# Masked cross-attention and a gated feed-forward with table-decoded weights

A Trainium2 kernel in raw Bass, and a series of changes to it. Each change is traced through the code, then its result is given.

The kernel runs cross-attention over 16 batches, each in 16 steps of four sub-steps, and then a gated feed-forward over groups of 512 rows of `xmid`. The tensor engine forms scores in `ps_s` for the row maxima and in `ps_t` for the exponentials, sums values in `ps_o`, and fits side jobs into `ps_j`: projections, transposes of the maxima, and weight decoding from one-hot indices. The vector engine takes maxima, cuts q and k into bfloat16 parts and builds the one-hots, while the scalar engine does exponentials, roundings and copies out of PSUM. The sync and gpsimd engines move data with DMA, and gpsimd also masks the context and casts the indices. Order between engines is kept by cumulative semaphore counts written by hand, most of them derived from the batch, the step or the `JOBS` list.

## The inputs

The reference program's inputs, by name, type and shape:

~~~text
x: float32 [16, 256, 512]
ctx_2048: float32 [16, 256, 512]
mask_Bx1x2048_fk1: float32 [16, 1, 512]
L0_xattn_Wq: float32 [256, 256]
L0_xattn_bq: float32 [256]
L0_xattn_Wk: float32 [256, 256]
L0_xattn_bk: float32 [256]
L0_xattn_Wv: float32 [256, 256]
L0_xattn_bv: float32 [256]
L0_ffn_lut: float32 [16]
L0_ffn_gate_idx: int32 [1376, 512]
L0_ffn_up_idx: int32 [1376, 512]
L0_ffn_down_idx: int32 [512, 1376]
~~~

## The kernel

This version passes the check below. Parts that the changes do not touch are left out, as marked.

~~~python
from contextlib import ExitStack
import concourse.bass as bass
from concourse import mybir
ALU = mybir.AluOpType
ACT = mybir.ActivationFunctionType
X = mybir.AxisListType.X
F32 = mybir.dt.float32
F16 = mybir.dt.float16
BF16 = mybir.dt.bfloat16
I32 = mybir.dt.int32
U32 = mybir.dt.uint32
P = 128
B, C, T = 16, 256, 512
H, D = 16, 16
INTER, LUT = 1376, 16
KT = T // P
IT = -(-INTER // P)
ILAST = INTER - (IT - 1) * P
GATE0, UP0, DOWN0 = 0, KT * INTER, 2 * KT * INTER
WCOLS = DOWN0 + IT * T
WB = WCOLS // B
CH = WB // 4
Q = 32
LQ = LUT // 4
NEG = 1.0e6
EPS = 1e-5
SLOTS = 6
QPART = (0, 0, 1, 0, 2, 1)
KPART = (0, 1, 0, 2, 0, 1)
MROW = SLOTS * D
XROW = MROW + SLOTS
SROWS = XROW + 2
DW = D + 1
GT = 512
GTT = GT // P
JOBS = {0: ["L0"], 1: ["L1"], 2: ["L2"], 3: ["T", "v"], 4: ["q"], 5: ["k"], 6: ["L3"], 7: ["T"],
        8: ["L4"], 9: ["L5"], 10: ["L6"], 11: ["T", "v"], 12: ["q"], 13: ["k"], 14: ["L7"], 15: ["T"]}
SBANKS = 3
STEPS = 16
ORDER = [(g, name) for g in range(STEPS) for name in JOBS[g]]
LAST_ORDER = [(g, name) for g, name in ORDER if name[0] == "L" or (name == "T" and g < 15)]
NJ = len(ORDER)
AHEAD = 5
FIRST = ["q", "k", "v", "q", "k", "v", "T"]
PER = {c: sum(name[0] == c for _, name in ORDER) for c in "LqkvT"}
def max_bank(m):
    return m % (4 * H) % SBANKS
def max_bank_before(m):
    return next(k for k in range(m - 1, -99, -1) if max_bank(k) == max_bank(m))
def wait(eng, sem, value):
    if not (isinstance(value, int) and value <= 0):
        eng.wait_ge(sem, value)
def settle(eng, sem):
    eng.sem_inc(sem, 1)
def batches(eng, body):
    body(0, 0)
    body(1, 1)
    with eng.Fori(1, B // 2 - 1) as pair:
        body(pair * 2, 0)
        body(pair * 2 + 1, 1)
    body(B - 2, 0, load=False)
    body(B - 1, 1, load=False, last=True)
def jobs_of(last):
    return LAST_ORDER if last else ORDER
def ordinal(b, k, last=False):
    if k < 0 and isinstance(b, int) and b == 0:
        return FIRST[k], FIRST[:len(FIRST) + k + 1].count(FIRST[k])
    order, back = (ORDER, b - 1) if k < 0 else (jobs_of(last), b)
    kind = order[k][1][0]
    here = sum(name[0] == kind for _, name in order[:k % len(order) + 1])
    return kind, FIRST.count(kind) + PER[kind] * back + here
def build(nc, x, ctx, mask, wq, bq, wk, bk, wv, bv, lut, idx, out):
    xmid = nc.dram_tensor("xmid", [B, C, T], F32, kind="Internal").ap()
    mask_rows = nc.dram_tensor("mask_rows", [B, 2, SLOTS, T], BF16, kind="Internal").ap()
    den_rows = nc.dram_tensor("den_rows", [2, H // 2, T], F32, kind="Internal").ap()
    with ExitStack() as keep:
        w_hi = keep.enter_context(nc.sbuf_tensor("w_hi", [P, WCOLS], F16))
        w_lo = keep.enter_context(nc.sbuf_tensor("w_lo", [P, WCOLS], F16))
        scales = keep.enter_context(nc.sbuf_tensor("scales", [P, 4], F32))
        ident16 = keep.enter_context(nc.sbuf_tensor("ident16", [P, P], F16))
# ... lines 81 to 85 left out
def attention(nc, st, x, ctx, mask, wq, bq, wk, bk, wv, bv, lut, idx, xmid, mask_rows, den_rows,
              w_hi, w_lo, scales, ident16):
    def sb(name, shape, dt=F32):
        return st.enter_context(nc.sbuf_tensor(name, shape, dt))
    def sem(name):
        return st.enter_context(nc.semaphore(name))
# ... lines 92 to 135 left out
    ps_s = st.enter_context(nc.psum_tensor("ps_s", [P, SBANKS, 512], F32))
    ps_t = st.enter_context(nc.psum_tensor("ps_t", [P, 2, 512], F32))
    ps_o = st.enter_context(nc.psum_tensor("ps_o", [P, 512], F32))
    ps_j = st.enter_context(nc.psum_tensor("ps_j", [P, 2, 512], F32))
# ... lines 140 to 180 left out
    NSTACK = 16 * (2 * SLOTS + 2)
    def jobs_through(b, k):
        return len(FIRST) + NJ * b + k + 1
    with nc.Block() as block:
        @block.sync
        def _(sp):
            def load_inputs(b, par):
                sp.dma_start(x_in[:], x[bass.ds(b, 1), :, :].rearrange("o (t p) f -> p (o t) f", p=P)).then_inc(inp, 16)
                sp.dma_start(c_in[:], ctx[bass.ds(b, 1), :, :].rearrange("o (t p) f -> p (o t) f", p=P)).then_inc(inp, 16)
                sp.dma_start(mb[:, par, :], mask[bass.ds(b, 1), 0, :].to_broadcast([P, T])).then_inc(inp, 16)
                with nc.allow_non_contiguous_dma("512 mask values, positions to the partitions"):
                    sp.dma_start(mcol[:, par, :], mask[bass.ds(b, 1), 0, :].rearrange("o (j p) -> p (o j)", p=P)
                                 ).then_inc(inp, 16)
            def stack(b, half, readers):
                sp.wait_ge(parts_rdy, b * 4 + 2 * half + 2)
                settle(sp, settled)
                wait(sp, t_done, readers)
                for slot in range(SLOTS):
                    for dst, src, part in ((qs, qp, QPART[slot]), (ks, kp, KPART[slot])):
                        sp.dma_start(dst[slot * D:(slot + 1) * D, half, :, :],
                                     src[:, part, :]).then_inc(stack_in[half], 16)
                for side, dst in ((0, qs), (1, ks)):
                    rows = mask_rows[bass.ds(b, 1), side, :, :].rearrange("o s t -> (o s) t")
                    sp.dma_start(dst[MROW:XROW, half, :, :],
                                 rows.unsqueeze(1).to_broadcast([SLOTS, 8, T])).then_inc(stack_in[half], 16)
            def gather(b, s):
                if isinstance(b, int) and 4 * b + s == 0:
                    return
                half, g2 = ((s - 1) % 4) // 2, (s - 1) % 2
                sp.wait_ge(o_rdy, b * 4 + s)
                settle(sp, settled)
                wait(sp, res_rdy, b * 2 + (-2, -1, -1, 0)[s])
                for i in range(4):
                    sp.dma_start(num[64 * g2 + 16 * i:64 * g2 + 16 * i + 16, half, :],
                                 o_sb[32 * i:32 * i + 16, g2, :]).then_inc(gathered[g2], 16)
                sp.dma_start(den[32 * g2:32 * g2 + 32, half, :], o_sb[D:P:32, g2, :]).then_inc(gathered[g2], 16)
            def max_rows(n, half, g2):
                sp.wait_ge(emptied["T"], n + 1)
                for part in range(2):
                    sp.dma_start(qs[XROW + part:XROW + part + 1, half, 4 * g2:4 * g2 + 4, :],
                                 mt[:, g2, part, :]).then_inc(max_in, 16)
            def load_indices(b, c):
                if not (isinstance(b, int) and b == 0 and c == 0):
                    sp.wait_ge(idxf_rdy, b * 4 + c)
                    settle(sp, settled)
                sp.dma_start(idx_in[:], idx[bass.ds(b, 1), c, :, :, :].rearrange("o p g n -> p (o g) n")
                             ).then_inc(idx_sem, 16)
            load_inputs(0, 0)
            sp.dma_start(num[0:B, 0, :], mask.rearrange("b o t -> b (o t)")).then_inc(mask_in, 16)
            for dst, src in ((wq_sb, wq), (wk_sb, wk), (wv_sb, wv)):
                sp.dma_start(dst[:], src.rearrange("(k p) o -> p k o", p=P)).then_inc(const_in, 16)
            sp.dma_start(b_sb[:, 0:2], bq).then_inc(const_in, 16)
            sp.dma_start(b_sb[:, 2:4], bk).then_inc(const_in, 16)
            sp.dma_start(bv_b[:], bv.to_broadcast([P, C])).then_inc(const_in, 16)
            sp.dma_start(lut_b[:, 0, :], lut.to_broadcast([P, LUT])).then_inc(small_in, 16)
            with nc.allow_non_contiguous_dma("every fourth entry of the table"):
                for a in range(4):
                    sp.dma_start(lut_q[Q * a:Q * a + Q, 0, :], lut[:, a:LUT:4].to_broadcast([Q, LQ])
                                 ).then_inc(small_in, 16)
            load_indices(0, 0)
            for side in range(2):
                sp.wait_ge(mparts_rdy, side + 1)
                for slot in range(SLOTS):
                    part = (QPART, KPART)[side][slot]
                    src = o_sb[0:B, side, :] if part < 2 else xr[0:B, :]
                    at = part if part < 2 else side
                    sp.dma_start(mask_rows[:, side, slot, :],
                                 src.bitcast(BF16)[:, at * T:(at + 1) * T]).then_inc(mrow_out, 16)
            sp.wait_ge(mem_rdy, 1)
            sp.wait_ge(mrow_out, 2 * 16 * SLOTS)
            stack(0, 0, 0)
            sp.wait_ge(xn_rdy, 1)
            sp.wait_ge(cm_rdy, 1)
            load_inputs(1, 1)
            max_rows(0, 0, 0)
            load_indices(0, 1)
            load_indices(0, 2)
            def body(b, par, load=True, last=False):
                load_indices(b, 3)
                stack(b, 1, b * 64)
                gather(b, 0)
                max_rows(b * 4 + 1, 0, 1)
                if not last:
                    load_indices(b + 1, 0)
                gather(b, 1)
                max_rows(b * 4 + 2, 1, 0)
                if load:
                    sp.wait_ge(xn_rdy, b + 2)
                    settle(sp, settled)
                    sp.wait_ge(cm_rdy, b + 2)
                    settle(sp, settled)
                    sp.wait_ge(emptied["v"], b * 2 + 2)
                    settle(sp, settled)
                    sp.wait_ge(emptied["k"], b * 2 + 2)
                    settle(sp, settled)
                    load_inputs(b + 2, par)
                if not last:
                    stack(b + 1, 0, b * 64 + 32)
                gather(b, 2)
                if not last:
                    load_indices(b + 1, 1)
                max_rows(b * 4 + 3, 1, 1)
                gather(b, 3)
                if not last:
                    load_indices(b + 1, 2)
                    max_rows(b * 4 + 4, 0, 0)
            batches(sp, body)
            gather(B, 0)
        @block.gpsimd
        def _(pool):
            pool.memset(ident[:], 0.0).then_inc(ident_rdy, 1)
# ... lines 292 to 294 left out
            def mask_context(b, par, jobs):
                pool.wait_ge(inp, (b + 1) * 64)
                wait(pool, job_done, jobs)
                for t in range(2):
                    ins = pool.tensor_tensor(cm[:, t, :], c_in[:, t, :], mb[:, par, :], ALU.mult)
                ins.then_inc(cm_rdy, 1)
            def inv_std(b):
                pool.wait_ge(var_rdy, b + 1)
                pool.tensor_tensor(rstd[:], ve[:], mhalf[:], ALU.pow).then_inc(rstd_rdy, 1)
            def cast_indices(b, c):
                pool.wait_ge(idx_sem, (b * 4 + (c + 1)) * 16)
                wait(pool, hot_rdy, b * 4 + (c - 1))
                settle(pool, settled)
                pool.tensor_copy(idxf[:, c % 2, :, :], idx_in[:]).then_inc(idxf_rdy, 1)
            pool.wait_ge(half_rdy, 1)
            mask_context(0, 0, 0)
            inv_std(0)
            for c in range(3):
                cast_indices(0, c)
            def finish(b, half):
                u = b * 2 + half
                pool.wait_ge(rden_rdy, u + 1)
                settle(pool, settled)
                pool.dma_start(den_rows[half, :, :].rearrange("h (c t) -> (h c) t", t=64),
                               rden[:, half, :]).then_inc(bounce, 16)
                wait(pool, stored, u * 16)
                settle(pool, settled)
                pool.dma_start(xr[:], x[bass.ds(b, 1), half * P:(half + 1) * P, :]
                               .rearrange("o p f -> (o p) f")).then_inc(rb_in, 16)
                pool.wait_ge(bounce, (u + 1) * 16)
                settle(pool, settled)
                pool.dma_start(rb[:], den_rows[half, :, :].unsqueeze(1).to_broadcast([8, D, T])
                               ).then_inc(rb_in, 16)
# ... lines 328 to 333 left out
                pool.wait_ge(sum_rdy, u + 1)
                settle(pool, settled)
                pool.dma_start(xmid[bass.ds(b, 1), half * P:(half + 1) * P, :].rearrange("o p f -> (o p) f"),
                               xr[:]).then_inc(stored, 16)
            def load_tm(b, par):
                m8 = mask[bass.ds(b, 1), 0, :].rearrange("o (c t) -> o c t", t=64)
                pool.dma_start(tm[:, par, :], m8.to_broadcast([8, 8, 64])).then_inc(tm_in, 16)
            def body(b, par, load=True, last=False):
                if not last:
                    mask_context(b + 1, 1 - par, jobs_through(b, -1))
                    inv_std(b + 1)
                cast_indices(b, 3)
                load_tm(b, par)
                if not last:
                    cast_indices(b + 1, 0)
                if not (isinstance(b, int) and b == 0):
                    finish(b - 1, 1)
                if not last:
                    for c in range(1, 3):
                        cast_indices(b + 1, c)
                finish(b, 0)
            pool.wait_ge(mrow_out, 2 * 16 * SLOTS)
# ... lines 356 to 359 left out
        def _(act):
            def round_part(b, half, which, part):
                parts = (qp, kp)[which]
                if part == 0:
                    act.wait_ge(emptied["qk"[which]], b * 2 + (half + 1))
                    if half == 0:
                        wait(act, stack_in[1], b * NSTACK)
                    else:
                        act.wait_ge(stack_in[0], (b + 1) * NSTACK)
                else:
                    act.wait_ge(rest_rdy, b * 4 + (2 * half + which + 1))
                act.activation(parts[:, part, :], (full, rest)[part][:], ACT.Copy).then_inc(rounded, 1)
            def take_out(n, p2, before):
                act.wait_ge(pv_done, n * 4 + 4)
                wait(act, gathered[p2], before * GATHER)
                act.activation(o_sb[:, p2, :], ps_o[:], ACT.Copy).then_inc(o_rdy, 1)
            for half in range(2):
                for which in range(2):
                    for part in range(2):
                        round_part(0, half, which, part)
            def body(b, par, load=True, last=False):
                order = jobs_of(last)
                for g in range(STEPS):
                    for i in range(4):
                        m = 4 * g + i
                        act.wait_ge(t_done, b * 64 + (m + 1))
                        if i == 0:
                            wait(act, pv_done, b * 16 + (g - 1))
                        act.activation(probs[:, g % 2, i, :], ps_t[:, m % 2, :], ACT.Exp,
                                       scale=0.25).then_inc(exp_done, 1)
                        for gk, name in order:
                            if gk == g - 1 and name in "qk" and i % 2 == 0:
                                round_part(b + 1, g // 8, "qk".index(name), i // 2)
                        s = g // 4
                        if g % 4 == 0 and i == 1 and not (isinstance(b, int) and b == 0 and s == 0):
                            take_out(b * 4 + (s - 1), (s - 1) % 2, b * 2 + (-1, 0, 0, 1)[s])
                    for k, (gk, name) in enumerate(order):
                        if gk == g and name[0] == "L":
                            c, part = int(name[1]) // 2, int(name[1]) % 2
                            act.wait_ge(job_done, jobs_through(b, k))
                            w = (w_hi, w_lo)[part]
                            act.activation(w[:, bass.ds(b * WB + c * CH, CH)], ps_j[:, k % 2, 0:CH],
                                           ACT.Copy).then_inc(emptied["L"], 1)
            act.wait_ge(mem_rdy, 1)
            act.wait_ge(mrow_out, 2 * 16 * SLOTS)
            batches(act, body)
            take_out(4 * B - 1, 1, 2 * B - 1)
        @block.vector
        def _(dve):
            class Chain:
                base, per, b, k = 0, 0, 0, 0
            def link(ins):
                Chain.k += 1
                ins.then_inc(dv, 1)
                dve.wait_ge(dv, Chain.b * Chain.per + (Chain.base + Chain.k))
            dve.memset(mhalf[:], -0.5).then_inc(half_rdy, 1)
            def norm_stats(b):
                dve.wait_ge(inp, (b + 1) * 64)
                for t in range(2):
                    ins = dve.bn_stats(stats[:, t, :], x_in[:, t, :])
                link(ins)
                settle(dve, settled)
                for t in range(2):
                    ins = dve.bn_aggr(mv[:, t, :], stats[:, t, :])
                link(ins)
                dve.tensor_scalar(ve[:], mv[:, :, 1], EPS, None, ALU.add).then_inc(var_rdy, 1)
            def normalise(b, jobs):
                dve.wait_ge(rstd_rdy, b + 1)
                wait(dve, job_done, jobs)
                for t in range(2):
                    ins = dve.tensor_scalar(xn[:, t, :], x_in[:, t, :], mv[:, t, 0:1], rstd[:, t:t + 1],
                                            ALU.subtract, ALU.mult)
                ins.then_inc(xn_rdy, 1)
            def cut(parts, stage, cuts):
                if stage == 1:
                    dve.wait_ge(rounded, cuts * 2 + 1)
                    dve.tensor_tensor(rest[:], full[:], parts[:, 0, :], ALU.subtract).then_inc(rest_rdy, 1)
                if stage == 3:
                    dve.wait_ge(rounded, cuts * 2 + 2)
                    dve.tensor_tensor(parts[:, 2, :], rest[:], parts[:, 1, :], ALU.subtract
                                      ).then_inc(parts_rdy, 1)
            def take_q(b, par, half, job, slot):
                dve.wait_ge(job_done, job)
                dve.scalar_tensor_tensor(out=full[:], in0=ps_j[:, slot, :], scalar=b_sb[:, half:half + 1],
                                         in1=mb[:, par, :], op0=ALU.add, op1=ALU.mult).then_inc(emptied["q"], 1)
            def take_k(b, par, half, job, slot):
                dve.wait_ge(job_done, job)
                dve.scalar_tensor_tensor(out=full[:], in0=mb[:, par, :], scalar=b_sb[:, 2 + half:3 + half],
                                         in1=ps_j[:, slot, :], op0=ALU.mult, op1=ALU.add
                                         ).then_inc(emptied["k"], 1)
            def take_v(b, par, half, job, slot, j):
                if j == 0:
                    dve.wait_ge(job_done, job)
                    wait(dve, pv_done, (b - 1) * 16)
                ins = dve.scalar_tensor_tensor(
                    out=vt[:, par, half, j, :, 0:D],
                    in0=bv_b[:, half * P:(half + 1) * P].rearrange("p (h d) -> p h d", d=D),
                    scalar=mcol[:, par, j:j + 1],
                    in1=ps_j[:, slot, j * P:(j + 1) * P].rearrange("p (h d) -> p h d", d=D),
                    op0=ALU.mult, op1=ALU.add)
                if j == 3:
                    ins.then_inc(emptied["v"], 1)
            def take_max(n, g2, job, slot):
                dve.wait_ge(job_done, job)
                wait(dve, max_in, (n - 1) * 32)
                link(dve.tensor_scalar(mt[:, g2, 0, :], ps_j[0:16, slot, 0:P], -1.0, None, ALU.mult))
                dve.scalar_tensor_tensor(out=mt[:, g2, 1, :], in0=ps_j[0:16, slot, 0:P], scalar=-1.0,
                                         in1=mt[:, g2, 0, :], op0=ALU.mult, op1=ALU.subtract
                                         ).then_inc(emptied["T"], 1)
            def maxima(b, hb, i):
                m = 4 * hb + i
                dve.wait_ge(s_done, b * 64 + (m + 1))
                col = 4 * (hb % 4) + i
                dve.tensor_reduce(mx[:, (hb // 4) % 2, col:col + 1], ps_s[:, max_bank(m), :], X,
                                  ALU.max).then_inc(mx_done, 1)
            def hot(b, c, job, t):
                if t == 0:
                    dve.wait_ge(idxf_rdy, b * 4 + (c + 1))
                    wait(dve, job_done, job)
                ins = dve.tensor_scalar(onehot[:, c % 2, t, :, :], idxf[:, c % 2, :, :], entry[:, t:t + 1], None,
                                        ALU.is_equal)
                if t == LQ - 1:
                    ins.then_inc(hot_rdy, 1)
            def masked_inverse(b, par, half):
                u = b * 2 + half
                for p2 in range(2):
                    dve.wait_ge(gathered[p2], (u + 1) * GATHER)
                dve.wait_ge(tm_in, (b + 1) * 16)
                link(dve.reciprocal(rden[:, half, :], den[:, half, :]))
                wait(dve, bounce, (u - 1) * 16)
                dve.tensor_tensor(rden[:, half, :], rden[:, half, :], tm[:, par, :], ALU.mult
                                  ).then_inc(rden_rdy, 1)
# ... lines 492 to 544 left out
            for half in range(2):
                take_q(0, 0, half, 3 * half + 1, (3 * half + 1) % 2)
                for stage in range(4):
                    cut(qp, stage, 2 * half)
                take_k(0, 0, half, 3 * half + 2, (3 * half + 2) % 2)
                for stage in range(4):
                    cut(kp, stage, 2 * half + 1)
                for j in range(4):
                    take_v(0, 0, half, 3 * half + 3, (3 * half + 3) % 2, j)
                if half == 0:
                    prepare_table()
            for h in range(AHEAD):
                for i in range(4):
                    maxima(0, h, i)
                if h == 3:
                    take_max(0, 0, 7, 1)
            for c in range(2):
                for t in range(LQ):
                    hot(0, c, 0, t)
            Chain.base, Chain.per, Chain.k = Chain.k, LINKS, 0
            def body(b, par, load=True, last=False):
                order = jobs_of(last)
                Chain.b, Chain.k = b, 0
                last_of = {name: jobs_through(b, k) for k, (_, name) in enumerate(order)}
                for g in range(STEPS):
                    hb = g + AHEAD
                    for i in range(4):
                        if hb < H or not last:
                            maxima(b, hb, i)
                        for k, (gk, name) in enumerate(order):
                            if gk == g and name == "T" and i == 0:
                                take_max(b * 4 + (g // 4 + 1), (g // 4 + 1) % 2, jobs_through(b, k), k % 2)
                            if gk == g - 1 and name == "q":
                                cut(qp, i, b * 4 + (4 + 2 * (g // 8)))
                            if gk == g - 1 and name == "k":
                                cut(kp, i, b * 4 + (5 + 2 * (g // 8)))
                            if gk == g - 1 and name == "v" and i < 2:
                                for j in (2 * i, 2 * i + 1):
                                    take_v(b + 1, 1 - par, g // 8, jobs_through(b, k), k % 2, j)
                    for at, c, job in ((3, 2, "L1"), (7, 3, "L3"), (11, 0, "L5"), (15, 1, "L7")):
                        if g == at and (at < 8 or not last):
                            for t in range(LQ):
                                hot(b + at // 8, c, last_of[job], t)
                    for k, (gk, name) in enumerate(order):
                        if gk != g:
                            continue
                        job, half = jobs_through(b, k), g // 8
                        if name == "q":
                            take_q(b + 1, 1 - par, half, job, k % 2)
                        if name == "k":
                            take_k(b + 1, 1 - par, half, job, k % 2)
                    if g == 0 and not last:
                        norm_stats(b + 1)
                    if g == 2 and not last:
                        normalise(b + 1, jobs_through(b, -1))
                    if g == 6 and not (isinstance(b, int) and b == 0):
                        masked_inverse(b - 1, 1 - par, 1)
                    if g == 13:
                        masked_inverse(b, par, 0)
                if isinstance(b, int) and b == 0:
                    Chain.base -= LINKS - Chain.k
            batches(dve, body)
            Chain.base, Chain.b = Chain.base + LINKS * (B - 1) + Chain.k, 0
            Chain.k = 0
            masked_inverse(B - 1, 1, 1)
        @block.tensor
        def _(pe):
            def job_matmuls(b, name, g, slot):
                todo = []
                half = g // 8
                cols = slice(half * P, (half + 1) * P)
                if name in "qk":
                    w, src = (wq_sb, xn) if name == "q" else (wk_sb, cm)
                    for t in range(2):
                        todo.append((ps_j[:, slot, :], w[:, t, cols], src[:, t, :], t == 0, t == 1))
# ... lines 620 to 631 left out
            def run(todo, count):
                for _ in range(min(count, len(todo))):
                    dst, lhs, rhs, start, stop = todo.pop(0)
                    ins = pe.matmul(dst, lhs, rhs, start=start, stop=stop)
                    if not todo:
                        ins.then_inc(job_done, 1)
            def scores_for_max(b, hb, i):
                half, h = (hb // 8) % 2, hb % 8
                m = 4 * hb + i
                wait(pe, mx_done, b * 64 + (max_bank_before(m) + 1))
                pe.matmul(ps_s[:, max_bank(m), :], qs[0:XROW, half, h, i * P:(i + 1) * P],
                          ks[0:XROW, half, h, :], start=True, stop=True).then_inc(s_done, 1)
            def turn_max(n2, slot):
                pe.transpose(ps_j[0:16, slot, 0:P], mx[:, n2, :], ident[:]).then_inc(job_done, 1)
            def before_job(b, k, last, name):
                kind, through = ordinal(b, k - 2, last)
                pe.wait_ge(emptied[kind], through)
                if name == "q":
                    pe.wait_ge(xn_rdy, b + 2)
                if name in "kv":
                    pe.wait_ge(cm_rdy, b + 2)
                if name[0] == "L":
                    pe.wait_ge(hot_rdy, b * 4 + (int(name[1]) // 2 + 1))
            def values(b, par, g):
                s, j = g // 4, g % 4
                half, h0 = s // 2, 4 * (s % 2)
                pe.wait_ge(exp_done, b * 64 + (4 * g + 4))
                if j == 0:
                    wait(pe, o_rdy, b * 4 + s)
                if g % 8 == 0:
                    pe.wait_ge(emptied["v"], b * 2 + (half + 1))
                for i in range(4):
                    ins = pe.matmul(ps_o[32 * i:32 * i + DW, :], vt[:, par, half, j, h0 + i, :],
                                    probs[:, g % 2, i, :], start=(j == 0), stop=(j == 3))
                ins.then_inc(pv_done, 1)
# ... lines 667 to 683 left out
            def body(b, par, load=True, last=False):
                order = jobs_of(last)
                for g in range(STEPS):
                    s, j = g // 4, g % 4
                    half, h0 = s // 2, 4 * (s % 2)
                    hb = g + AHEAD
                    more = hb < H or not last
                    if hb == 8:
                        pe.wait_ge(stack_in[1], (b + 1) * NSTACK)
                    if hb == 16 and more:
                        pe.wait_ge(stack_in[0], (b + 2) * NSTACK)
                    todo, mine = [], [(k, name) for k, (gk, name) in enumerate(order) if gk == g]
                    first = 2 if len(mine) > 1 else 0
                    for i in range(4):
                        m = 4 * g + i
                        if more and j == 0:
                            for ahead in ((0, 1, 2), (3,), (), ())[i]:
                                scores_for_max(b, hb, ahead)
                        if j == 0 and i == 0:
                            pe.wait_ge(max_in, (b * 4 + (s + 1)) * 32)
                        wait(pe, exp_done, b * 64 + (m - 1))
                        pe.matmul(ps_t[:, m % 2, :], ks[0:SROWS, half, h0 + i, j * P:(j + 1) * P],
                                  qs[0:SROWS, half, h0 + i, :], start=True, stop=True).then_inc(t_done, 1)
                        if more and j > 0:
                            scores_for_max(b, hb, i)
                        for k, name in mine:
                            if name == "T":
                                if i == 1:
                                    before_job(b, k, last, name)
                                    pe.wait_ge(mx_done, (b * 4 + (s + 2)) * 16)
                                    turn_max((s + 1) % 2, k % 2)
                            elif i >= first:
                                if i == first:
                                    before_job(b, k, last, name)
                                    todo = job_matmuls(b, name, g, k % 2)
                                    total = len(todo)
                                unit = 4 if name[0] == "L" else 1
                                share = lambda q: q * total // (4 - first) // unit * unit
                                run(todo, share(i + 1 - first) - share(i - first))
                        if i == 0:
                            if g > 0:
                                values(b, par, g - 1)
                            elif not (isinstance(b, int) and b == 0):
                                values(b - 1, 1 - par, STEPS - 1)
            batches(pe, body)
            values(B - 1, 1, STEPS - 1)
GATHER = 16 * 5
LINKS = 2 + 4 + 2
def ffn(nc, st, xmid, out, w_hi, w_lo, scales, ident16):
    def sb(name, shape, dt=F32):
        return st.enter_context(nc.sbuf_tensor(name, shape, dt))
    def sem(name):
        return st.enter_context(nc.semaphore(name))
    NG = B * C // GT
# ... lines 738 to 750 left out
    ps_g = st.enter_context(nc.psum_tensor("ps_g", [P, 2, 512], F32))
    ps_u = st.enter_context(nc.psum_tensor("ps_u", [P, 2, 512], F32))
    ps_d = st.enter_context(nc.psum_tensor("ps_d", [P, 2, 512], F32))
    ps_x = st.enter_context(nc.psum_tensor("ps_x", [P, 2, 1024], F16))
# ... lines 755 to 772 left out
    def width(i):
        return P if i < IT - 1 else ILAST
    def groups(eng, body):
        body(0, 0)
        body(1, 1)
        with eng.Fori(1, NG // 2 - 1) as pair:
            body(pair * 2, 0)
            body(pair * 2 + 1, 1)
        body(NG - 2, 0)
        body(NG - 1, 1, last=True)
    per_group = GT // C
    rows = lambda a, n: a[bass.ds(n * per_group, per_group), :, :].rearrange("b (t p) f -> p (b t) f", p=P)
    with nc.Block() as block:
        @block.sync
        def _(sp):
            sp.dma_start(xg[:, 0, :, :], rows(xmid, 0)).then_inc(x_sem, 16)
            def body(n, par, last=False):
                if not last:
                    wait(sp, res_rdy, n * GTT)
                    settle(sp, settled)
                    sp.wait_ge(xs_rdy, (n + 1) * GTT)
                    settle(sp, settled)
                    sp.dma_start(xg[:, 1 - par, :, :], rows(xmid, n + 1)).then_inc(x_sem, 16)
                for t in range(GTT):
                    sp.wait_ge(res_rdy, n * GTT + (t + 1))
                    settle(sp, settled)
                    b, r = n * per_group + t // 2, (t % 2) * P
                    sp.dma_start(out[bass.ds(b, 1), r:r + P, :].rearrange("o p f -> (o p) f"),
                                 res[:, t % 2, :]).then_inc(stored[t % 2], 16)
# ... lines 802 to 805 left out
        def _(pool):
            pool.memset(mhalf[:], -0.5).then_inc(half_rdy, 1)
            pool.wait_ge(half_rdy, 1)
            def inv_std(n):
                pool.wait_ge(var_rdy, n + 1)
                pool.tensor_tensor(rstd[:], ve[:], mhalf[:], ALU.pow).then_inc(rstd_rdy, 1)
            inv_std(0)
            def body(n, par, last=False):
                if not last:
                    inv_std(n + 1)
            groups(pool, body)
        @block.scalar
        def _(act):
            def take_turned(n, par):
                for t in range(GTT):
                    act.wait_ge(turned, n * GTT + (t + 1))
                    act.activation(xt[:, par, :, :, t * P:(t + 1) * P],
                                   ps_x[:, t % 2, :].rearrange("p (a k t) -> p a k t", a=2, k=KT),
                                   ACT.Copy).then_inc(xt_rdy, 1)
            take_turned(0, 0)
            def body(n, par, last=False):
                for i in range(IT):
                    w = width(i)
                    act.wait_ge(gate_done, n * IT + (i + 1))
                    wait(act, h_rdy, n * IT + (i - 1))
                    act.activation(sil[0:w, i % 2, :], ps_g[0:w, i % 2, :], ACT.Silu,
                                   scale=scales[0:w, 0:1]).then_inc(sil_rdy, 1)
                if not last:
                    take_turned(n + 1, 1 - par)
            groups(act, body)
        @block.vector
        def _(dve):
# ... lines 838 to 849 left out
            def parts(n, par):
                dve.wait_ge(rstd_rdy, n + 1)
                wait(dve, turned, n * GTT)
                for t in range(GTT):
                    dve.tensor_scalar(xs[:, t % 2, :], xg[:, par, t, :], mv[:, t, 0:1], rstd[:, t:t + 1],
                                      ALU.subtract, ALU.mult).then_inc(xs_rdy, 1)
                    dve.wait_ge(xs_rdy, n * GTT + (t + 1))
                    dve.tensor_copy(xh[:, t, 0, :], xs[:, t % 2, :]).then_inc(xh_rdy, 1)
                    dve.wait_ge(xh_rdy, (n * GTT + t) * 2 + 1)
                    dve.tensor_tensor(xh[:, t, 1, :], xs[:, t % 2, :], xh[:, t, 0, :], ALU.subtract
                                      ).then_inc(xh_rdy, 1)
            norm(0, 0)
            parts(0, 0)
            def body(n, par, last=False):
                for i in range(IT):
                    w = width(i)
                    dve.wait_ge(sil_rdy, n * IT + (i + 1))
                    dve.wait_ge(up_done, n * IT + (i + 1))
                    if i == 0:
                        wait(dve, down_done, n * GTT)
                    dve.scalar_tensor_tensor(out=hf[0:w, i % 2, :], in0=sil[0:w, i % 2, :],
                                             scalar=scales[0:w, 1:2], in1=ps_u[0:w, i % 2, :],
                                             op0=ALU.mult, op1=ALU.mult).then_inc(h_rdy, 1)
                    dve.wait_ge(h_rdy, n * IT + (i + 1))
                    dve.tensor_copy(ht[0:w, i, 0, :], hf[0:w, i % 2, :]).then_inc(ht_rdy, 1)
                    dve.wait_ge(ht_rdy, (n * IT + i) * 2 + 1)
                    dve.tensor_tensor(ht[0:w, i, 1, :], hf[0:w, i % 2, :], ht[0:w, i, 0, :], ALU.subtract
                                      ).then_inc(ht_rdy, 1)
                    if i == 6 and not last:
                        norm(n + 1, 1 - par)
                    if i == 7 and not last:
                        parts(n + 1, 1 - par)
                for t in range(GTT):
                    dve.wait_ge(down_done, n * GTT + (t + 1))
                    wait(dve, stored[t % 2], (n * 2 + t // 2) * 16)
                    dve.scalar_tensor_tensor(out=res[:, t % 2, :], in0=ps_d[:, t % 2, :],
                                             scalar=scales[:, 2:3], in1=xg[:, par, t, :],
                                             op0=ALU.mult, op1=ALU.add).then_inc(res_rdy, 1)
            groups(dve, body)
        @block.tensor
        def _(pe):
            def turn(n, par):
                for t in range(GTT):
                    pe.wait_ge(xh_rdy, (n * GTT + (t + 1)) * 2)
                    wait(pe, xt_rdy, n * GTT + (t - 1))
                    for part in range(2):
                        for k in range(KT):
                            c = (part * KT + k) * P
                            ins = pe.transpose(ps_x[:, t % 2, c:c + P], xh[:, t, part, k * P:(k + 1) * P],
                                               ident16[:])
                    ins.then_inc(turned, 1)
            turn(0, 0)
            def body(n, par, last=False):
                pe.wait_ge(xt_rdy, (n + 1) * GTT)
                for i in range(IT):
                    w = width(i)
                    for base, ps, done, free in ((GATE0, ps_g, gate_done, sil_rdy), (UP0, ps_u, up_done, h_rdy)):
                        wait(pe, free, n * IT + (i - 1))
                        for k in range(KT):
                            c = base + k * INTER + i * P
                            for wp, part in ((w_hi, 0), (w_hi, 1), (w_lo, 0)):
                                first, end = k == 0 and wp is w_hi and part == 0, k == KT - 1 and wp is w_lo
                                ins = pe.matmul(ps[0:w, i % 2, :], wp[:, c:c + w], xt[:, par, part, k, :],
                                                start=first, stop=end)
                        ins.then_inc(done, 1)
                if not last:
                    turn(n + 1, 1 - par)
                pe.wait_ge(ht_rdy, (n + 1) * (2 * IT))
                for t in range(GTT):
                    wait(pe, res_rdy, n * GTT + (t - 1))
                    for i in range(IT):
                        w = width(i)
                        c = DOWN0 + i * T
                        for wp, part in ((w_hi, 0), (w_lo, 0), (w_hi, 1)):
                            ins = pe.matmul(ps_d[:, t % 2, :], ht[0:w, i, part, t * P:(t + 1) * P],
                                            wp[0:w, c:c + T], start=(i == 0 and wp is w_hi and part == 0),
                                            stop=(i == IT - 1 and part == 1))
                    ins.then_inc(down_done, 1)
            groups(pe, body)
def kernel(x, ctx_2048, mask_Bx1x2048_fk1, L0_xattn_Wq, L0_xattn_bq, L0_xattn_Wk, L0_xattn_bk, L0_xattn_Wv,
# ... lines 930 to 935 left out
    def tiles(i):
        t = a(i).T
        pad = -t.shape[0] % P
        t = np.pad(t, ((0, pad), (0, 0)))
        return t.reshape(-1, P, t.shape[1]).transpose(1, 0, 2).reshape(P, -1)
    def by_row(v):
        v = a(v)
        return v.reshape(2, H // 2, D, -1).transpose(0, 2, 1, 3).reshape(v.shape)
    def spread(i):
        i = i.reshape(4, Q, B, 4, CH).transpose(2, 3, 1, 0, 4)
        return c(np.broadcast_to(i[:, :, None], (B, 4, 4, Q, 4, CH)).reshape(B, 4, P, 4, CH))
# ... lines 947 to 955 left out
    args = [nc.dram_tensor(n, v.shape, mybir.dt.from_np(v.dtype), kind="ExternalInput").ap()
            for n, v in arrays.items()]
    out = nc.dram_tensor("out", [B, C, T], F32, kind="ExternalOutput").ap()
# ... lines 959 to 962 left out
~~~

## The check

Each version is built for the chip and then run in the instruction-level simulator with its race detector on. The run must end, and the outputs must be finite and agree with the reference within bounds. A version can fail by a data race (a PSUM bank conflict among them), a semaphore race, a deadlock, NaN or inf, wrong values, a read of memory that it has not written, or a refusal by the build. The simulator fills memory that was never written with NaN and refuses most reads of bytes that still belong to an earlier tile.

## Change 1, to the kernel above

~~~diff
--- before.py
+++ after.py
@@ -558,9 +558,8 @@
                     maxima(0, h, i)
                 if h == 3:
                     take_max(0, 0, 7, 1)
-            for c in range(2):
-                for t in range(LQ):
-                    hot(0, c, 0, t)
+            for quarter in range(4):
+                hot(0, 0, 0, quarter)
             Chain.base, Chain.per, Chain.k = Chain.k, LINKS, 0
             def body(b, par, load=True, last=False):
                 order = jobs_of(last)
@@ -578,13 +577,16 @@
                                 cut(qp, i, b * 4 + (4 + 2 * (g // 8)))
                             if gk == g - 1 and name == "k":
                                 cut(kp, i, b * 4 + (5 + 2 * (g // 8)))
-                            if gk == g - 1 and name == "v" and i < 2:
-                                for j in (2 * i, 2 * i + 1):
-                                    take_v(b + 1, 1 - par, g // 8, jobs_through(b, k), k % 2, j)
-                    for at, c, job in ((3, 2, "L1"), (7, 3, "L3"), (11, 0, "L5"), (15, 1, "L7")):
-                        if g == at and (at < 8 or not last):
-                            for t in range(LQ):
-                                hot(b + at // 8, c, last_of[job], t)
+                            if gk == g - 1 and name == "v":
+                                take_v(b + 1, 1 - par, g // 8, jobs_through(b, k), k % 2, i)
+                        if g == 0:
+                            hot(b, 1, jobs_through(b, -1), i)
+                        if g == 2:
+                            hot(b, 2, last_of["L1"], i)
+                        if g == 4:
+                            hot(b, 3, last_of["L3"], i)
+                        if g == 10 and not last:
+                            hot(b + 1, 0, last_of["L5"], i)
                     for k, (gk, name) in enumerate(order):
                         if gk != g:
                             continue
@@ -597,9 +599,9 @@
                         norm_stats(b + 1)
                     if g == 2 and not last:
                         normalise(b + 1, jobs_through(b, -1))
-                    if g == 6 and not (isinstance(b, int) and b == 0):
+                    if g == 8 and not (isinstance(b, int) and b == 0):
                         masked_inverse(b - 1, 1 - par, 1)
-                    if g == 13:
+                    if g == 15:
                         masked_inverse(b, par, 0)
                 if isinstance(b, int) and b == 0:
                     Chain.base -= LINKS - Chain.k
~~~

The change spreads the `hot` and `take_v` calls over the four sub-steps, moves the `hot` calls to other steps, and runs `masked_inverse` two steps later. Two things are to be checked: whether the job each moved `hot` waits for can finish without vector work issued after that wait, and whether the `dv` counts in `link` stay matched with `masked_inverse` at its new steps.

`hot(b, 3, last_of["L3"], i)` runs in step 4, and at i = 0 its `wait(dve, job_done, job)` asks in batch 0 for `jobs_through(0, 7)` = 7 + 0 + 7 + 1 = 15. `JOBS` places `L3` in step 6. In each sub-step `maxima(b, hb, i)` precedes `hot`, so the vector program stops there after 20 maxima before the loop, 16 in steps 0 to 3 and one more: `mx_done` reaches 37.

In step 5 the tensor engine has hb = 10, and `scores_for_max(b, hb, i)` begins with m = 40. `max_bank_before(40)` is 37, so it waits for `mx_done` 38. That maximum belongs to step 4, sub-step 1, behind the stopped `hot`. Vector work waits for job 15, job 15 stands behind step 5, and step 5 waits for vector work. The circle is closed.

`link` counts in program order. With `masked_inverse` at steps 8 and 15, batch 0 still has 2 + 4 + 1 = 7 links, and `Chain.base -= LINKS - Chain.k` takes off 1. Those counts match, but the program never leaves step 4.

Verdict: it deadlocks.

Result: the version deadlocked.

~~~text
DeadlockException: Deadlock detected!
simulate(): machine quiescent with 19 timeline(s) still parked — deadlock:
  core 0 I-1395: parked on SemWait { wait: SyncWait { sync_type: semaphore, id: 129, ant_name: Some("q_out"), wait_mode: sem_ge_imm, wait_value: Some(3), wait_reg: None }, receive_overhead_ns: 4 }
  core 0 I-149: parked on SemWait { wait: SyncWait { sync_type: semaphore, id: 132, ant_name: Some("max_out"), wait_mode: sem_ge_imm, wait_value: Some(3), wait_reg: None }, receive_overhead_ns: 0 }
  core 0 I-3268: parked on SemWait { wait: SyncWait { sync_type: semaphore, id: 128, ant_name: Some("job_done"), wait_mode: sem_ge_imm, wait_value: Some(15), wait_reg: None }, receive_overhead_ns: 7 }
[cut]
~~~

## Change 2, to the kernel above

~~~diff
--- before.py
+++ after.py
@@ -388,10 +388,10 @@
                         act.activation(probs[:, g % 2, i, :], ps_t[:, m % 2, :], ACT.Exp,
                                        scale=0.25).then_inc(exp_done, 1)
                         for gk, name in order:
-                            if gk == g - 1 and name in "qk" and i % 2 == 0:
+                            if gk == g - 1 and name in "qk" and i % 2 == 1:
                                 round_part(b + 1, g // 8, "qk".index(name), i // 2)
                         s = g // 4
-                        if g % 4 == 0 and i == 1 and not (isinstance(b, int) and b == 0 and s == 0):
+                        if g % 4 == 0 and i == 2 and not (isinstance(b, int) and b == 0 and s == 0):
                             take_out(b * 4 + (s - 1), (s - 1) % 2, b * 2 + (-1, 0, 0, 1)[s])
                     for k, (gk, name) in enumerate(order):
                         if gk == g and name[0] == "L":
@@ -433,6 +433,7 @@
             def cut(parts, stage, cuts):
                 if stage == 1:
                     dve.wait_ge(rounded, cuts * 2 + 1)
+                    wait(dve, parts_rdy, cuts)
                     dve.tensor_tensor(rest[:], full[:], parts[:, 0, :], ALU.subtract).then_inc(rest_rdy, 1)
                 if stage == 3:
                     dve.wait_ge(rounded, cuts * 2 + 2)
@@ -440,10 +441,12 @@
                                       ).then_inc(parts_rdy, 1)
             def take_q(b, par, half, job, slot):
                 dve.wait_ge(job_done, job)
+                wait(dve, rest_rdy, b * 4 + 2 * half)
                 dve.scalar_tensor_tensor(out=full[:], in0=ps_j[:, slot, :], scalar=b_sb[:, half:half + 1],
                                          in1=mb[:, par, :], op0=ALU.add, op1=ALU.mult).then_inc(emptied["q"], 1)
             def take_k(b, par, half, job, slot):
                 dve.wait_ge(job_done, job)
+                dve.wait_ge(rest_rdy, b * 4 + (2 * half + 1))
                 dve.scalar_tensor_tensor(out=full[:], in0=mb[:, par, :], scalar=b_sb[:, 2 + half:3 + half],
                                          in1=ps_j[:, slot, :], op0=ALU.mult, op1=ALU.add
                                          ).then_inc(emptied["k"], 1)
@@ -574,10 +577,9 @@
                         for k, (gk, name) in enumerate(order):
                             if gk == g and name == "T" and i == 0:
                                 take_max(b * 4 + (g // 4 + 1), (g // 4 + 1) % 2, jobs_through(b, k), k % 2)
-                            if gk == g - 1 and name == "q":
-                                cut(qp, i, b * 4 + (4 + 2 * (g // 8)))
-                            if gk == g - 1 and name == "k":
-                                cut(kp, i, b * 4 + (5 + 2 * (g // 8)))
+                            if name in "qk" and (gk, i) in ((g - 1, 2), (g - 2, 0)):
+                                which = "qk".index(name)
+                                cut((qp, kp)[which], 1 if i else 3, b * 4 + (4 + 2 * (g // 8) + which))
                             if gk == g - 1 and name == "v" and i < 2:
                                 for j in (2 * i, 2 * i + 1):
                                     take_v(b + 1, 1 - par, g // 8, jobs_through(b, k), k % 2, j)
@@ -720,7 +722,7 @@
                                 unit = 4 if name[0] == "L" else 1
                                 share = lambda q: q * total // (4 - first) // unit * unit
                                 run(todo, share(i + 1 - first) - share(i - first))
-                        if i == 0:
+                        if i == 1:
                             if g > 0:
                                 values(b, par, g - 1)
                             elif not (isinstance(b, int) and b == 0):
~~~

The change moves `round_part`, `take_out`, `cut` and `values` to later sub-steps and adds waits on `rest_rdy` and `parts_rdy`. Two things are to be checked: whether `full` and `rest` keep each q or k part until its last reader finishes, and whether the new positions of `values` and `take_out` leave no cycle among `exp_done`, `pv_done` and `o_rdy`.

`take_q` writes `full` at the end of step 4 and `take_k` at the end of step 5. Between them q is rounded in sub-step 1 and subtracted in sub-step 2. Cut n waits for `rounded` 2n + 1 before it adds to `rest_rdy`. In batch 0 `take_k` waits for `rest_rdy` 4 + 1 = 5, so cut 4 and its rounding have read `full`. The next writer of `rest` is cut 5 in step 6, sub-step 2. `wait(dve, parts_rdy, cuts)` asks for 5, given by q's stage 3 after `rounded` 10, when the scalar engine has also read `rest`. `take_q` waits in the same way for the k cut before it, so both buffers keep each part.

`values(b, par, g - 1)` needs `exp_done` 64b + 4g, all from step g − 1. At g = 4s that call has j = 3 and awaits no `o_rdy`. `take_out` follows the third exponential and awaits `pv_done` 16b + g. The highest `exp_done` that the tensor engine awaits up to that exponential's score is 64b + 4g + 1, the step's first. The `o_rdy` from `take_out` is awaited in step g + 1, so no count depends on itself.

Verdict: it passes the check.

Result: the version passed the check.

## Change 3, to the kernel above

~~~diff
--- before.py
+++ after.py
@@ -219,12 +219,6 @@
                 for part in range(2):
                     sp.dma_start(qs[XROW + part:XROW + part + 1, half, 4 * g2:4 * g2 + 4, :],
                                  mt[:, g2, part, :]).then_inc(max_in, 16)
-            def load_indices(b, c):
-                if not (isinstance(b, int) and b == 0 and c == 0):
-                    sp.wait_ge(idxf_rdy, b * 4 + c)
-                    settle(sp, settled)
-                sp.dma_start(idx_in[:], idx[bass.ds(b, 1), c, :, :, :].rearrange("o p g n -> p (o g) n")
-                             ).then_inc(idx_sem, 16)
             load_inputs(0, 0)
             sp.dma_start(num[0:B, 0, :], mask.rearrange("b o t -> b (o t)")).then_inc(mask_in, 16)
             for dst, src in ((wq_sb, wq), (wk_sb, wk), (wv_sb, wv)):
@@ -237,7 +231,6 @@
                 for a in range(4):
                     sp.dma_start(lut_q[Q * a:Q * a + Q, 0, :], lut[:, a:LUT:4].to_broadcast([Q, LQ])
                                  ).then_inc(small_in, 16)
-            load_indices(0, 0)
             for side in range(2):
                 sp.wait_ge(mparts_rdy, side + 1)
                 for slot in range(SLOTS):
@@ -253,15 +246,10 @@
             sp.wait_ge(cm_rdy, 1)
             load_inputs(1, 1)
             max_rows(0, 0, 0)
-            load_indices(0, 1)
-            load_indices(0, 2)
             def body(b, par, load=True, last=False):
-                load_indices(b, 3)
                 stack(b, 1, b * 64)
                 gather(b, 0)
                 max_rows(b * 4 + 1, 0, 1)
-                if not last:
-                    load_indices(b + 1, 0)
                 gather(b, 1)
                 max_rows(b * 4 + 2, 1, 0)
                 if load:
@@ -277,12 +265,9 @@
                 if not last:
                     stack(b + 1, 0, b * 64 + 32)
                 gather(b, 2)
-                if not last:
-                    load_indices(b + 1, 1)
                 max_rows(b * 4 + 3, 1, 1)
                 gather(b, 3)
                 if not last:
-                    load_indices(b + 1, 2)
                     max_rows(b * 4 + 4, 0, 0)
             batches(sp, body)
             gather(B, 0)
@@ -301,11 +286,19 @@
             def inv_std(b):
                 pool.wait_ge(var_rdy, b + 1)
                 pool.tensor_tensor(rstd[:], ve[:], mhalf[:], ALU.pow).then_inc(rstd_rdy, 1)
-            def cast_indices(b, c):
+            def load_indices(b, c):
+                pool.dma_start(idx_in[:], idx[bass.ds(b, 1), c, :, :, :].rearrange("o p g n -> p (o g) n")
+                               ).then_inc(idx_sem, 16)
+            def cast_indices(b, c, load=True):
                 pool.wait_ge(idx_sem, (b * 4 + (c + 1)) * 16)
                 wait(pool, hot_rdy, b * 4 + (c - 1))
                 settle(pool, settled)
                 pool.tensor_copy(idxf[:, c % 2, :, :], idx_in[:]).then_inc(idxf_rdy, 1)
+                if load:
+                    pool.wait_ge(idxf_rdy, b * 4 + (c + 1))
+                    settle(pool, settled)
+                    load_indices(b + (c + 1) // 4, (c + 1) % 4)
+            load_indices(0, 0)
             pool.wait_ge(half_rdy, 1)
             mask_context(0, 0, 0)
             inv_std(0)
@@ -342,7 +335,7 @@
                 if not last:
                     mask_context(b + 1, 1 - par, jobs_through(b, -1))
                     inv_std(b + 1)
-                cast_indices(b, 3)
+                cast_indices(b, 3, load=not last)
                 load_tm(b, par)
                 if not last:
                     cast_indices(b + 1, 0)
@@ -381,6 +374,9 @@
                 order = jobs_of(last)
                 for g in range(STEPS):
                     for i in range(4):
+                        s = g // 4
+                        if g % 4 == 0 and i == 0 and not (isinstance(b, int) and b == 0 and s == 0):
+                            take_out(b * 4 + (s - 1), (s - 1) % 2, b * 2 + (-1, 0, 0, 1)[s])
                         m = 4 * g + i
                         act.wait_ge(t_done, b * 64 + (m + 1))
                         if i == 0:
@@ -390,9 +386,6 @@
                         for gk, name in order:
                             if gk == g - 1 and name in "qk" and i % 2 == 0:
                                 round_part(b + 1, g // 8, "qk".index(name), i // 2)
-                        s = g // 4
-                        if g % 4 == 0 and i == 1 and not (isinstance(b, int) and b == 0 and s == 0):
-                            take_out(b * 4 + (s - 1), (s - 1) % 2, b * 2 + (-1, 0, 0, 1)[s])
                     for k, (gk, name) in enumerate(order):
                         if gk == g and name[0] == "L":
                             c, part = int(name[1]) // 2, int(name[1]) % 2
@@ -700,6 +693,10 @@
                             for ahead in ((0, 1, 2), (3,), (), ())[i]:
                                 scores_for_max(b, hb, ahead)
                         if j == 0 and i == 0:
+                            if g > 0:
+                                values(b, par, g - 1)
+                            elif not (isinstance(b, int) and b == 0):
+                                values(b - 1, 1 - par, STEPS - 1)
                             pe.wait_ge(max_in, (b * 4 + (s + 1)) * 32)
                         wait(pe, exp_done, b * 64 + (m - 1))
                         pe.matmul(ps_t[:, m % 2, :], ks[0:SROWS, half, h0 + i, j * P:(j + 1) * P],
@@ -720,11 +717,8 @@
                                 unit = 4 if name[0] == "L" else 1
                                 share = lambda q: q * total // (4 - first) // unit * unit
                                 run(todo, share(i + 1 - first) - share(i - first))
-                        if i == 0:
-                            if g > 0:
-                                values(b, par, g - 1)
-                            elif not (isinstance(b, int) and b == 0):
-                                values(b - 1, 1 - par, STEPS - 1)
+                        if i == 0 and j > 0:
+                            values(b, par, g - 1)
             batches(pe, body)
             values(B - 1, 1, STEPS - 1)
 GATHER = 16 * 5
~~~

The change issues the index loads from gpsimd, chained through `cast_indices`, and at each fourth step moves `values` and `take_out` ahead of the first score and exponential. Two things are to be checked: whether each `idx_in` load follows the cast of the previous one with matching `idx_sem` counts, and whether the moved `values` and `take_out` wait only on work already issued.

`load_indices(0, 0)` stands before the first cast. Each `cast_indices` waits for `(b * 4 + (c + 1)) * 16` on `idx_sem`, copies `idx_in`, waits for its own `idxf_rdy` at `b * 4 + (c + 1)`, and then issues the next load. The casts run (0,0) to (0,2), then (b,3), (b+1,0), (b+1,1), (b+1,2) in each body; the last casts only (15,3), with `load=not last` false. That makes 64 casts and 1 + 63 loads, 1024 increments, one load in flight at a time. The Trainium skill's DMA page says that the full 16 means all data landed. Each load follows the finished cast, and the counts match.

At g = 4s the moved `values` call has j = 3 and waits only for `exp_done` 64b + 4g, from exponentials of step g − 1. It adds the last of the `pv_done` 16b + g that `take_out` awaits, and it precedes score 4g. The `gathered` count covers the quarter two earlier, taken out eight steps before. Both wait only on work issued earlier.

Verdict: it passes the check.

Result: the version passed the check.

## Change 4, on top of change 2

~~~diff
--- before.py
+++ after.py
@@ -446,7 +446,6 @@
                                          in1=mb[:, par, :], op0=ALU.add, op1=ALU.mult).then_inc(emptied["q"], 1)
             def take_k(b, par, half, job, slot):
                 dve.wait_ge(job_done, job)
-                dve.wait_ge(rest_rdy, b * 4 + (2 * half + 1))
                 dve.scalar_tensor_tensor(out=full[:], in0=mb[:, par, :], scalar=b_sb[:, 2 + half:3 + half],
                                          in1=ps_j[:, slot, :], op0=ALU.mult, op1=ALU.add
                                          ).then_inc(emptied["k"], 1)
~~~

The change removes from `take_k` the wait on `rest_rdy` that stands before its write of `full`. Two things are to be checked: whether the q subtraction in stage 1 of `cut` is known to have finished reading `full` before `take_k` writes it, and whether the q `round_part` read of `full` is also ordered before that write.

In batch 0 the q cut is number 4. Its stage 1 reads `full` in step 5, sub-step 2, after `maxima` for m = 42; its stage 3 comes only in step 6. `take_k` stands at the end of step 5, after `maxima` for m = 43, and its one wait is `job_done` 14. The tensor engine issues score m = 43 before it ends that job, and that score waits for `mx_done` 41, the maximum for m = 40. The `s_done` wait of `maxima` for m = 43 proves no more. The subtraction is the third vector instruction after m = 40, so nothing proves that it is complete: the write of `full` races with its read.

Stage 1 begins with `dve.wait_ge(rounded, cuts * 2 + 1)`, count 9, which is q's `round_part` with part 0, the scalar read of `full`. That wait precedes `take_k`, so this read is ordered.

The Trainium skill's PSUM page calls the VectorE queue strict FIFO, and no page describes the write overtaking this read on a chip. The breach is of the race detector's rule.

Verdict: it fails with a data race.

Result: the version failed with a data race.

~~~text
RaceCondition: Single-core race (core 0)
WRITE(full) without proper synchronization with prior op READ(full) which is DVE instruction #159, but this WRITE is only synchronized with DVE instructions through #156.
Prior Instruction I-3289 : DVE TensorTensor wait:S[parts_rdy]>=4 out=[dt.float32@rest_set:[[512, 128], [1, 512]]] in=[dt.float32@full_set:[[512, 128], [1, 512]], dt.bfloat16@qp_set:[[1536, 128], [1, 512]]] op=AluOpType.subtract  update:S[rest_rdy]++1
[cut]
~~~

## Change 5, on top of change 2

~~~diff
--- before.py
+++ after.py
@@ -441,7 +441,6 @@
                                       ).then_inc(parts_rdy, 1)
             def take_q(b, par, half, job, slot):
                 dve.wait_ge(job_done, job)
-                wait(dve, rest_rdy, b * 4 + 2 * half)
                 dve.scalar_tensor_tensor(out=full[:], in0=ps_j[:, slot, :], scalar=b_sb[:, half:half + 1],
                                          in1=mb[:, par, :], op0=ALU.add, op1=ALU.mult).then_inc(emptied["q"], 1)
             def take_k(b, par, half, job, slot):
~~~

The change removes from `take_q` the wait on `rest_rdy` that stands before its write of `full`. Two things are to be checked: whether the preceding k subtraction in stage 1 of `cut` is known to have finished reading `full` before `take_q` writes it, and whether the preceding k `round_part` read of `full` is also ordered before that write.

`cut` has two stages that act, and stage 3 begins with `dve.wait_ge(rounded, cuts * 2 + 2)`. In batch 0 the k cut of half 0 is number 5: stage 1 reads `full` in step 6, and stage 3 waits for `rounded` 12 in step 7. The twelfth rounding has part 1 and first waits for `rest_rdy` at `b * 4 + (2 * half + which + 1)` = 4 + 2 = 6, the increment of cut 5's stage 1. So the subtraction is known to be complete in step 7, and the next `take_q` stands in step 12. For half 1, cut 7 passes `rounded` 16 in step 15, ahead of `take_q` in step 4 of the next batch. Before the loop, cuts 1 and 3 run all four stages and pass `rounded` 4 and 8.

`(full, rest)[part][:]` shows that only part 0 of `round_part` reads `full`. For cut 5 that is the eleventh rounding, and stage 1 itself waits for `cuts * 2 + 1` = 11. That wait also precedes the next `take_q`, so the scalar read is ordered before the write.

Verdict: it passes the check.

Result: the version passed the check.

## Change 6, to the kernel above

~~~diff
--- before.py
+++ after.py
@@ -381,6 +381,9 @@
                 order = jobs_of(last)
                 for g in range(STEPS):
                     for i in range(4):
+                        s = g // 4
+                        if g % 4 == 0 and i == 0 and not (isinstance(b, int) and b == 0 and s == 0):
+                            take_out(b * 4 + (s - 1), (s - 1) % 2, b * 2 + (-1, 0, 0, 1)[s])
                         m = 4 * g + i
                         act.wait_ge(t_done, b * 64 + (m + 1))
                         if i == 0:
@@ -390,9 +393,6 @@
                         for gk, name in order:
                             if gk == g - 1 and name in "qk" and i % 2 == 0:
                                 round_part(b + 1, g // 8, "qk".index(name), i // 2)
-                        s = g // 4
-                        if g % 4 == 0 and i == 1 and not (isinstance(b, int) and b == 0 and s == 0):
-                            take_out(b * 4 + (s - 1), (s - 1) % 2, b * 2 + (-1, 0, 0, 1)[s])
                     for k, (gk, name) in enumerate(order):
                         if gk == g and name[0] == "L":
                             c, part = int(name[1]) // 2, int(name[1]) % 2
@@ -700,6 +700,10 @@
                             for ahead in ((0, 1, 2), (3,), (), ())[i]:
                                 scores_for_max(b, hb, ahead)
                         if j == 0 and i == 0:
+                            if g > 0:
+                                values(b, par, g - 1)
+                            elif not (isinstance(b, int) and b == 0):
+                                values(b - 1, 1 - par, STEPS - 1)
                             pe.wait_ge(max_in, (b * 4 + (s + 1)) * 32)
                         wait(pe, exp_done, b * 64 + (m - 1))
                         pe.matmul(ps_t[:, m % 2, :], ks[0:SROWS, half, h0 + i, j * P:(j + 1) * P],
@@ -720,11 +724,8 @@
                                 unit = 4 if name[0] == "L" else 1
                                 share = lambda q: q * total // (4 - first) // unit * unit
                                 run(todo, share(i + 1 - first) - share(i - first))
-                        if i == 0:
-                            if g > 0:
-                                values(b, par, g - 1)
-                            elif not (isinstance(b, int) and b == 0):
-                                values(b - 1, 1 - par, STEPS - 1)
+                        if i == 0 and j > 0:
+                            values(b, par, g - 1)
             batches(pe, body)
             values(B - 1, 1, STEPS - 1)
 GATHER = 16 * 5
~~~

The change moves, at each fourth step, `values` ahead of the `max_in` wait and the first score, and `take_out` ahead of the first exponential. Two things are to be checked: whether the `pv_done` count that `take_out` awaits is reached without later scalar work, and whether `ps_o` is copied to `o_sb` before `values` starts the next group there.

`take_out` waits for `pv_done` at `n * 4 + 4`; with n = 4b + s − 1 and g = 4s that is 16b + g. The last of these increments comes from `values(b, par, g - 1)`, or at g = 0 from the previous batch's step 15. In its step only `scores_for_max` precedes it: at g = 4, m = 36 to 38, which need `mx_done` up to 64b + 36, supplied by `maxima` of step 3. The call has j = 3, so it awaits no `o_rdy`, and its `exp_done` count is 64b + 4g. The scalar engine issues those exponentials in step g − 1, ahead of `take_out`. The count is reached without later scalar work.

The next group's first `values` runs in step g + 1 under `if i == 0 and j > 0:`. Inside, its own j is 0, so `wait(pe, o_rdy, b * 4 + s)` applies. Each `take_out` adds one when its copy from `ps_o` to `o_sb` completes, and quarters 0 to 4b + s − 1 make exactly 4b + s. The matmuls with `start=(j == 0)` therefore follow the copy.

Verdict: it passes the check.

Result: the version passed the check.
